# Whole graph-attention diffusion kernel with residual layernorm: hand-synchronised five-engine pipeline over 16 graphs, split float32r matmuls, two-deep buffers

A Trainium2 kernel in raw Bass, reviewed for correctness before it was run.

## The reference

~~~python
import numpy as np
import jax
import jax.numpy as jnp
def _softmax(x, axis=-1):
    return jax.nn.softmax(x, axis=axis)
def _gelu(x):
    return jax.nn.gelu(x, approximate=True)
def _silu(x):
    return jax.nn.silu(x)
def _sigmoid(x):
    return jax.nn.sigmoid(x)
def _layernorm(x, axis=-1, eps=1e-05):
    m = jnp.mean(x, axis=axis, keepdims=True)
    v = jnp.var(x, axis=axis, keepdims=True)
    return (x - m) / jnp.sqrt(v + eps)
def _scatter_add(tgt, idx, src, axis=0):
    return tgt.at[idx].add(src)
def _segment_sum(src, seg, n):
    return jax.ops.segment_sum(src, seg, n)
kernel_name = 'mk_adj_resnorm_d1_adj_r2_3b1262'
def setup_inputs(seed: int=0):
    np.random.seed(seed)
    _w = jnp.asarray
    def _rec_inputs():
        import jax
        import jax.numpy as jnp
        _gk = jax.random.key(seed)
        x = -0.0002928 + 1 * jax.random.normal(jax.random.fold_in(_gk, 1), (16, 512, 256), jnp.float32)
        _w = (1.0 + jnp.arange(512, dtype=jnp.float32)) ** (-0.5)
        _w = _w / _w.mean()
        _pij = jnp.clip(0.015625 * _w[:, None] * _w[None, :], 0.0, 1.0)
        _a = jax.random.uniform(jax.random.fold_in(_gk, 2), (16, 512, 512)) < _pij
        _a = jnp.logical_or(_a, jnp.swapaxes(_a, -1, -2))
        _a = jnp.logical_or(_a, jnp.eye(512, dtype=bool))
        _af = _a.astype(jnp.float32)
        _af = _af * jax.random.uniform(jax.random.fold_in(_gk, 3), (16, 512, 512), jnp.float32, 0.05, 1)
        adj = _af
        return (x, adj)
    x, adj = _rec_inputs()
    def _L0_gnn_setup():
        import jax, jax.numpy as jnp
        import numpy as np
        B, N, DIN, DOUT, K = (4, 1024, 256, 256, 3)
        key = jax.random.key(seed)
        ks = jax.random.split(key, 8)
        X = jax.random.normal(ks[0], (B, N, DIN), dtype=jnp.float32)
        A = jax.random.uniform(ks[1], (B, N, N), dtype=jnp.float32)
        Wv = jax.random.normal(ks[2], (DIN, DOUT), dtype=jnp.float32) * 0.02
        bv = jax.random.normal(ks[3], (DOUT,), dtype=jnp.float32) * 0.02
        aw = jax.random.normal(ks[4], (2 * DOUT, 1), dtype=jnp.float32) * 0.05
        ab = jax.random.normal(ks[5], (1,), dtype=jnp.float32) * 0.05
        Wk = jax.random.normal(ks[6], (K, DIN, DOUT), dtype=jnp.float32) * 0.02
        bk = jax.random.normal(ks[7], (K, DOUT), dtype=jnp.float32) * 0.02
        return {'X': X, 'A': A, 'Wv': Wv, 'bv': bv, 'aw': aw, 'ab': ab, 'Wk': Wk, 'bk': bk}
    _L0_gnn_all = _L0_gnn_setup()
    _L0_gnn_in = {k: v for k, v in _L0_gnn_all.items() if k in ('Wv', 'bv', 'aw', 'ab', 'Wk', 'bk')}
    del _L0_gnn_all
    return {'x': x, 'adj': adj, 'L0_gnn_Wv': _L0_gnn_in['Wv'], 'L0_gnn_bv': _L0_gnn_in['bv'], 'L0_gnn_aw': _L0_gnn_in['aw'], 'L0_gnn_ab': _L0_gnn_in['ab'], 'L0_gnn_Wk': _L0_gnn_in['Wk'], 'L0_gnn_bk': _L0_gnn_in['bk']}
def reference(x, adj, L0_gnn_Wv, L0_gnn_bv, L0_gnn_aw, L0_gnn_ab, L0_gnn_Wk, L0_gnn_bk):
    import jax
    import jax.numpy as jnp
    def _L0_gnn_ref(X, A, Wv, bv, aw, ab, Wk, bk):
        import jax, jax.numpy as jnp
        import numpy as np
        B, N, DIN, DOUT, K = (4, 1024, 256, 256, 3)
        d = Wv.shape[1]
        Xw = X @ Wv + bv
        sj = Xw @ aw[:d, 0]
        si = Xw @ aw[d:, 0]
        e = jax.nn.leaky_relu(sj[:, None, :] + si[:, :, None] + ab[0], negative_slope=0.2)
        alpha_matrix = A * jnp.exp(e)
        transition = alpha_matrix / (jnp.sum(alpha_matrix, axis=-1, keepdims=True) + 1e-12)
        H = jnp.zeros(X.shape[:-1] + (d,), dtype=X.dtype)
        Xk = X
        for k in range(Wk.shape[0]):
            H = H + Xk @ Wk[k] + bk[k]
            Xk = jnp.einsum('bij,bjd->bid', transition, Xk)
        return jax.nn.relu(H)
    x = _layernorm(x + _L0_gnn_ref(x, adj, L0_gnn_Wv, L0_gnn_bv, L0_gnn_aw, L0_gnn_ab, L0_gnn_Wk, L0_gnn_bk), axis=-1)
    return x
_drawn_inputs = setup_inputs
def setup_inputs(seed=0):
    import zlib
    import numpy as np
    out = dict(_drawn_inputs(seed))
    spreads = {}
    factors = {'L0_gnn_Wv': 4.355, 'L0_gnn_bv': 23.591, 'L0_gnn_aw': 4.428}
    for name, (base, spread) in spreads.items():
        noise = np.random.default_rng([zlib.crc32(name.encode()), seed]).standard_normal(out[name].shape)
        drawn = base * np.exp(spread * noise) if base else spread * noise
        out[name] = jnp.asarray(drawn.astype(out[name].dtype))
    for name, factor in factors.items():
        out[name] = (out[name] * factor).astype(out[name].dtype)
    return out
~~~

## The kernel

A first version; none has passed the check yet.

The kernel computes the three-step attention diffusion, ReLU, residual and layernorm for 16 graphs of 512 nodes. It factors exp(leaky_relu(s)) into exp(0.2s)·max(1, exp(0.8s)), so the row factor cancels in the normalisation and the column factor is folded into the projected features. All projections are taken before diffusion, and each large matmul is done as three float32r products of high and low parts. The engines run a software pipeline, with the next graph's projections and attention matrix built beside the current graph's second application, ordered by monotonic semaphores that advance four per graph.

~~~python
from contextlib import ExitStack
import concourse.bass as bass
from concourse import mybir
ALU = mybir.AluOpType
ACT = mybir.ActivationFunctionType
F32 = mybir.dt.float32
F32R = mybir.dt.float32r
P = 128
ROWSUM_EPS = 1e-12
LN_EPS = 1e-5
PAR = 2
def build(nc, xT, adjT, x, Wv, bv, aw, ab, Wk, bk, out):
    G, N, D = x.shape
    NB = N // P
    KB = D // P
    STEPS = Wk.shape[0]
    assert NB == 4 and KB == 2 and STEPS == 3 and G % 2 == 0
    WA = 2 * D
    WB = D + 2
    SJ, SI = D, D + 1
    U1 = D + 2
    PAIR = NB // 2
    xT_of = xT.rearrange("(q u) p k n -> q u p k n", u=PAR)
    adjT_of = adjT.rearrange("(q u) p b n -> q u p b n", u=PAR)
    x_of = x.rearrange("(q u) (p b) d -> q u p (b d)", u=PAR, b=NB)
    out_of = out.rearrange("(q u) (p b) d -> q u p (b d)", u=PAR, b=NB)
    def done(g4, n):
        return g4 + n
    with ExitStack() as ctx:
        def sb(name, shape, dt=F32):
            return ctx.enter_context(nc.sbuf_tensor(name, shape, dt))
        def ps(name, shape):
            return ctx.enter_context(nc.psum_tensor(name, shape, F32))
        def sem(name):
            return ctx.enter_context(nc.semaphore(name))
        w_raw = sb("w_raw", [P, KB, WA + WB])
        w_hi = sb("w_hi", [P, KB, WA + WB], F32R)
        w_lo = sb("w_lo", [P, KB, WA + WB], F32R)
        wv = sb("wv", [P, KB, D])
        aw_row = sb("aw_row", [P, 2, D])
        bv_row = sb("bv_row", [P, D])
        bk_row = sb("bk_row", [P, STEPS, D])
        ab_col = sb("ab_col", [P, 1])
        aw_sum = sb("aw_sum", [P, D])
        b01_row = sb("b01_row", [P, D])
        product = sb("product", [P, 5, D])
        c_col = sb("c_col", [P, 1])
        bias_row = sb("bias_row", [P, WB])
        ident = sb("ident", [P, P])
        xT_in = [sb(f"xT_in{u}", [P, KB, N]) for u in range(PAR)]
        adj_in = [sb(f"adj_in{u}", [P, NB, N]) for u in range(PAR)]
        x_in = [sb(f"x_in{u}", [P, NB, D]) for u in range(PAR)]
        xT_hi = [sb(f"xT_hi{u}", [P, KB, N], F32R) for u in range(PAR)]
        xT_lo = [sb(f"xT_lo{u}", [P, KB, N], F32R) for u in range(PAR)]
        g0s = [sb(f"g0s{u}", [P, NB, WB]) for u in range(PAR)]
        g1 = [sb(f"g1_{u}", [P, NB, D]) for u in range(PAR)]
        factors = [sb(f"factors{u}", [P, NB, 2]) for u in range(PAR)]
        g2_hi = [sb(f"g2_hi{u}", [P, NB, U1], F32R) for u in range(PAR)]
        g2_lo = [sb(f"g2_lo{u}", [P, NB, U1], F32R) for u in range(PAR)]
        alpha = sb("alpha", [P, NB, N])
        al_hi = [sb(f"al_hi{u}", [P, NB, N], F32R) for u in range(PAR)]
        al_lo = [sb(f"al_lo{u}", [P, NB, N], F32R) for u in range(PAR)]
        denom = sb("denom", [P, NB])
        rcp = [sb(f"rcp{u}", [P, NB]) for u in range(PAR)]
        rcp_f = sb("rcp_f", [P, NB])
        v = sb("v", [P, NB, D])
        v_hi = sb("v_hi", [P, NB, D], F32R)
        v_lo = sb("v_lo", [P, NB, D], F32R)
        h = sb("h", [P, NB, D])
        y = sb("y", [P, NB, D])
        stats = sb("stats", [P, NB, 6])
        mean_gap = sb("mean_gap", [P, NB])
        mean_sum = sb("mean_sum", [P, NB])
        dev_sum = sb("dev_sum", [P, NB])
        gap_dev = sb("gap_dev", [P, NB])
        var = sb("var", [P, NB])
        minus_half = sb("minus_half", [P, PAIR])
        var_eps = sb("var_eps", [P, NB])
        minus_mean = sb("minus_mean", [P, NB])
        rstd = sb("rstd", [P, NB])
        shift = sb("shift", [P, NB])
        res = [sb(f"res{u}", [P, NB, D]) for u in range(PAR)]
        ps_a = ps("ps_a", [P, 2, WA])
        ps_b = ps("ps_b", [P, 512])
        ps_z = ps("ps_z", [P, N])
        ps_u = ps("ps_u", [P, NB, 512])
        w_loaded = sem("w_loaded")
        small_loaded = sem("small_loaded")
        xT_loaded = [sem(f"xT_loaded{u}") for u in range(PAR)]
        adj_loaded = [sem(f"adj_loaded{u}") for u in range(PAR)]
        x_loaded = [sem(f"x_loaded{u}") for u in range(PAR)]
        stored = [sem(f"stored{u}") for u in range(PAR)]
        zeroed = sem("zeroed")
        ident_ready = sem("ident_ready")
        setup = sem("setup")
        w_hi_ready = sem("w_hi_ready")
        w_ready = sem("w_ready")
        xh_ready = sem("xh_ready")
        x_split = sem("x_split")
        wa_done = sem("wa_done")
        wb_done = sem("wb_done")
        g1_ready = sem("g1_ready")
        g2_ready = sem("g2_ready")
        g0s_ready = sem("g0s_ready")
        z_done = sem("z_done")
        factors_done = sem("factors_done")
        fh_ready = sem("fh_ready")
        f_ready = sem("f_ready")
        rcpf_done = sem("rcpf_done")
        exp_done = sem("exp_done")
        alpha_done = sem("alpha_done")
        alh_ready = sem("alh_ready")
        al_ready = sem("al_ready")
        t1_done = sem("t1_done")
        denom_done = sem("denom_done")
        rcp_done = sem("rcp_done")
        v_done = sem("v_done")
        vh_ready = sem("vh_ready")
        v_ready = sem("v_ready")
        t2_done = sem("t2_done")
        h_done = sem("h_done")
        y_done = sem("y_done")
        stats_done = sem("stats_done")
        parts_done = sem("parts_done")
        gap_done = sem("gap_done")
        minus_done = sem("minus_done")
        eps_done = sem("eps_done")
        var_done = sem("var_done")
        mean_done = sem("mean_done")
        rstd_done = sem("rstd_done")
        norm_ready = sem("norm_ready")
        res_ready = sem("res_ready")
        SMALL = 16 * 5
        block = ctx.enter_context(nc.Block())
        LOOPED = 4 * (G - 2)
        @block.sync
        def _(sp):
            def load_xT(q, u, first=False):
                if not first:
                    sp.wait_ge(x_split, done(8 * q + 4 * u, -4))
                sp.dma_start(xT_in[u][:, :, :], xT_of[q, u]).then_inc(xT_loaded[u], 16)
            def load_adj(q, u, first=False):
                if not first:
                    sp.wait_ge(alpha_done, done(8 * q + 4 * u, -4))
                sp.dma_start(adj_in[u][:, :, :], adjT_of[q, u]).then_inc(adj_loaded[u], 16)
            def load_x(q, u, first=False):
                if not first:
                    sp.wait_ge(y_done, done(8 * q + 4 * u, -4))
                sp.dma_start(x_in[u][:, :, :].rearrange("p b d -> p (b d)"), x_of[q, u]).then_inc(x_loaded[u], 16)
            sp.dma_start(wv[:, :, :], Wv.rearrange("(k p) n -> p k n", p=P)).then_inc(small_loaded, 16)
            sp.dma_start(aw_row[:, :, :].rearrange("p a d -> p (a d)"),
                         aw.rearrange("n a -> a n").partition_broadcast(P)).then_inc(small_loaded, 16)
            load_xT(0, 0, first=True)
            sp.dma_start(w_raw[:, :, WA:WA + D], Wk[0].rearrange("(k p) n -> p k n", p=P)).then_inc(w_loaded, 16)
            sp.dma_start(bv_row[:, :], bv.partition_broadcast(P)).then_inc(small_loaded, 16)
            sp.dma_start(ab_col[:, :], ab.partition_broadcast(P)).then_inc(small_loaded, 16)
            sp.dma_start(bk_row[:, :, :], bk.partition_broadcast(P)).then_inc(small_loaded, 16)
            for k in range(1, STEPS):
                sp.dma_start(w_raw[:, :, (k - 1) * D:k * D], Wk[k].rearrange("(k p) n -> p k n", p=P))\
                    .then_inc(w_loaded, 16)
            load_adj(0, 0, first=True)
            load_xT(0, 1, first=True)
            load_adj(0, 1, first=True)
            for u in range(PAR):
                load_xT(1, u)
                load_adj(1, u)
                load_x(0, u, first=True)
            with sp.Fori(2, G // PAR, 1) as q:
                for u in range(PAR):
                    load_xT(q, u)
                    load_adj(q, u)
                    load_x(q - 1, u)
            for u in range(PAR):
                load_x(G // PAR - 1, u)
        @block.gpsimd
        def _(pool):
            nc.gpsimd.memset(ident[:, :], 0.0).then_inc(zeroed, 1)
            pool.wait_ge(zeroed, 1)
            nc.gpsimd.affine_select(out=ident[:, :], in_=ident[:, :], compare_op=ALU.not_equal, fill=1.0, base=0,
                                    pattern=[[-1, P]], channel_multiplier=1).then_inc(ident_ready, 1)
            nc.gpsimd.memset(minus_half[:, :], -0.5).then_inc(zeroed, 1)
            pool.wait_ge(zeroed, 2)
            def norm(g4, half):
                rows = slice(2 * half, 2 * half + 2)
                n = done(g4, 2 * half + 2)
                pool.wait_ge(mean_done, n)
                nc.gpsimd.tensor_scalar(minus_mean[:, rows], mean_sum[:, rows], -0.5, None, ALU.mult)\
                    .then_inc(minus_done, 2)
                pool.wait_ge(var_done, n)
                nc.gpsimd.tensor_scalar(var_eps[:, rows], var[:, rows], LN_EPS, None, ALU.add).then_inc(eps_done, 2)
                if half == 0:
                    pool.wait_ge(res_ready, g4)
                pool.wait_ge(eps_done, n)
                nc.gpsimd.tensor_tensor(rstd[:, rows], var_eps[:, rows], minus_half[:, :], ALU.pow)\
                    .then_inc(rstd_done, 2)
                pool.wait_ge(minus_done, n)
                pool.wait_ge(rstd_done, n)
                nc.gpsimd.tensor_tensor(shift[:, rows], minus_mean[:, rows], rstd[:, rows], ALU.mult)\
                    .then_inc(norm_ready, 2)
            with pool.Fori(0, 4 * G, 4) as g4:
                norm(g4, 0)
                norm(g4, 1)
        @block.tensor
        def _(pe):
            def products_a(g4, u):
                pe.wait_ge(x_split, done(g4, 4))
                for b in range(NB):
                    if b >= 2 or not isinstance(g4, int) or g4 >= 4:
                        pe.wait_ge(g2_ready, done(g4, b - 1))
                    rows = slice(b * P, (b + 1) * P)
                    for k in range(KB):
                        bank = ps_a[:, b % 2, :]
                        nc.tensor.matmul(bank, xT_hi[u][:, k, rows], w_hi[:, k, 0:WA], start=k == 0, stop=False)
                        nc.tensor.matmul(bank, xT_hi[u][:, k, rows], w_lo[:, k, 0:WA], start=False, stop=False)
                        last = nc.tensor.matmul(bank, xT_lo[u][:, k, rows], w_hi[:, k, 0:WA], start=False,
                                                stop=k == KB - 1)
                    last.then_inc(wa_done, 1)
            def products_b(g4, u, b):
                if b == 0:
                    pe.wait_ge(x_split, done(g4, 4))
                if not isinstance(g4, int) or g4 + b > 0:
                    pe.wait_ge(g0s_ready, done(g4, b))
                rows = slice(b * P, (b + 1) * P)
                for k in range(KB):
                    bank = ps_b[:, 0:WB]
                    cols = slice(WA, WA + WB)
                    nc.tensor.matmul(bank, xT_hi[u][:, k, rows], w_hi[:, k, cols], start=k == 0, stop=False)
                    nc.tensor.matmul(bank, xT_hi[u][:, k, rows], w_lo[:, k, cols], start=False, stop=False)
                    last = nc.tensor.matmul(bank, xT_lo[u][:, k, rows], w_hi[:, k, cols], start=False,
                                            stop=k == KB - 1)
                last.then_inc(wb_done, 1)
            def spread_si(g4, u):
                pe.wait_ge(g0s_ready, done(g4, 4))
                if not isinstance(g4, int) or g4 > 0:
                    pe.wait_ge(exp_done, g4)
                for b in range(NB):
                    last = nc.tensor.transpose(ps_z[:, b * P:(b + 1) * P],
                                               g0s[u][:, b, SI:SI + 1].to_broadcast([P, P]), ident[:, :])
                last.then_inc(z_done, 4)
            def apply_1(g4, u, b):
                if b == 0:
                    pe.wait_ge(al_ready, done(g4, 4))
                    pe.wait_ge(g2_ready, done(g4, 4))
                    pe.wait_ge(f_ready, done(g4, 4))
                if not isinstance(g4, int) or g4 > 0:
                    pe.wait_ge(h_done, done(g4, b - 3))
                cols = slice(b * P, (b + 1) * P)
                for j in range(NB):
                    nc.tensor.matmul(ps_u[:, b, 0:U1], al_hi[u][:, j, cols], g2_hi[u][:, j, :], start=j == 0,
                                     stop=False)
                    nc.tensor.matmul(ps_u[:, b, 0:U1], al_hi[u][:, j, cols], g2_lo[u][:, j, :], start=False,
                                     stop=False)
                    last = nc.tensor.matmul(ps_u[:, b, 0:U1], al_lo[u][:, j, cols], g2_hi[u][:, j, :], start=False,
                                            stop=j == NB - 1)
                last.then_inc(t1_done, 1)
            def apply_2(g4, u, b):
                if b == 0:
                    pe.wait_ge(v_ready, done(g4, 4))
                cols = slice(b * P, (b + 1) * P)
                for j in range(NB):
                    nc.tensor.matmul(ps_u[:, b, 0:D], al_hi[u][:, j, cols], v_hi[:, j, :], start=j == 0, stop=False)
                    nc.tensor.matmul(ps_u[:, b, 0:D], al_hi[u][:, j, cols], v_lo[:, j, :], start=False, stop=False)
                    last = nc.tensor.matmul(ps_u[:, b, 0:D], al_lo[u][:, j, cols], v_hi[:, j, :], start=False,
                                            stop=j == NB - 1)
                last.then_inc(t2_done, 1)
            pe.wait_ge(w_ready, 1)
            for b in range(NB):
                products_b(0, 0, b)
            pe.wait_ge(ident_ready, 1)
            spread_si(0, 0)
            pe.wait_ge(w_ready, 2)
            products_a(0, 0)
            for b in range(NB):
                products_b(4, 1, b)
            spread_si(4, 1)
            for b in range(NB):
                apply_1(0, 0, b)
            with pe.Fori(0, LOOPED, 8) as pair4:
                for u in range(PAR):
                    g4 = pair4 + 4 * u
                    products_a(g4 + 4, 1 - u)
                    for b in range(NB):
                        apply_2(g4, u, b)
                        products_b(g4 + 8, u, b)
                    apply_1(g4 + 4, 1 - u, 0)
                    spread_si(g4 + 8, u)
                    for b in range(1, NB):
                        apply_1(g4 + 4, 1 - u, b)
            products_a(LOOPED + 4, 1)
            for b in range(NB):
                apply_2(LOOPED, 0, b)
            for b in range(NB):
                apply_1(LOOPED + 4, 1, b)
            for b in range(NB):
                apply_2(LOOPED + 4, 1, b)
        @block.scalar
        def _(act):
            def split_x(g4, u, loads):
                act.wait_ge(xT_loaded[u], loads)
                if not isinstance(g4, int) or g4 >= 8:
                    act.wait_ge(wa_done, done(g4, -4))
                nc.scalar.activation(xT_hi[u][:, :, :], xT_in[u][:, :, :], ACT.Copy).then_inc(xh_ready, 4)
            def leave_a(g4, u, b):
                act.wait_ge(wa_done, done(g4, b + 1))
                if b == 0 and (not isinstance(g4, int) or g4 >= 8):
                    act.wait_ge(t1_done, done(g4, -4))
                    act.wait_ge(v_done, done(g4, -4))
                f = factors[u][:, b, 0:1]
                nc.scalar.activation(g2_hi[u][:, b, 0:D], ps_a[:, b % 2, D:WA], ACT.Copy, scale=f)
                nc.scalar.activation(g1[u][:, b, :], ps_a[:, b % 2, 0:D], ACT.Copy, scale=f).then_inc(g1_ready, 1)
            def factor(g4, u):
                act.wait_ge(g0s_ready, done(g4, 4))
                if not isinstance(g4, int) or g4 >= 8:
                    act.wait_ge(v_done, done(g4, -4))
                nc.scalar.activation(factors[u][:, :, :], g0s[u][:, :, D:WB], ACT.Exp, scale=0.25)\
                    .then_inc(factors_done, 4)
                act.wait_ge(factors_done, done(g4, 4))
                nc.scalar.activation(g2_hi[u][:, :, D:U1], factors[u][:, :, :], ACT.Copy).then_inc(fh_ready, 4)
            def exponential(g4, u, b):
                if b == 0:
                    act.wait_ge(z_done, done(g4, 4))
                    if not isinstance(g4, int) or g4 > 0:
                        act.wait_ge(al_ready, g4)
                nc.scalar.activation(alpha[:, b, :], ps_z[:, :], ACT.Exp, scale=-1.0, bias=g0s[u][:, b, SJ:SJ + 1])\
                    .then_inc(exp_done, 1)
            def alpha_high(g4, u, half):
                act.wait_ge(alpha_done, done(g4, 2 * half + 2))
                if half == 0 and (not isinstance(g4, int) or g4 >= 8):
                    act.wait_ge(t2_done, done(g4, -4))
                rows = slice(2 * half, 2 * half + 2)
                nc.scalar.activation(al_hi[u][:, rows, :], alpha[:, rows, :], ACT.Copy).then_inc(alh_ready, 2)
            def v_high(g4, half):
                act.wait_ge(v_done, done(g4, 2 * half + 2))
                if half == 0 and (not isinstance(g4, int) or g4 > 0):
                    act.wait_ge(t2_done, g4)
                rows = slice(2 * half, 2 * half + 2)
                nc.scalar.activation(v_hi[:, rows, :], v[:, rows, :], ACT.Copy).then_inc(vh_ready, 2)
            def normalise(g4, u, half, stores):
                act.wait_ge(norm_ready, done(g4, 2 * half + 2))
                if half == 0:
                    act.wait_ge(stored[u], stores)
                for b in range(2 * half, 2 * half + 2):
                    nc.scalar.activation(res[u][:, b, :], y[:, b, :], ACT.Identity, bias=shift[:, b:b + 1],
                                         scale=rstd[:, b:b + 1]).then_inc(res_ready, 1)
            def store(q, g4, u):
                act.wait_ge(res_ready, done(g4, 4))
                act.dma_start(out_of[q, u], res[u][:, :, :].rearrange("p b d -> p (b d)")).then_inc(stored[u], 16)
            split_x(0, 0, 16)
            act.wait_ge(setup, 4)
            act.wait_ge(w_loaded, 16 * STEPS)
            nc.scalar.activation(w_hi[:, :, WA:], w_raw[:, :, WA:], ACT.Copy).then_inc(w_hi_ready, 1)
            nc.scalar.activation(w_hi[:, :, 0:WA], w_raw[:, :, 0:WA], ACT.Copy).then_inc(w_hi_ready, 1)
            factor(0, 0)
            for b in range(NB):
                exponential(0, 0, b)
            leave_a(0, 0, 0)
            leave_a(0, 0, 1)
            split_x(4, 1, 16)
            leave_a(0, 0, 2)
            alpha_high(0, 0, 0)
            leave_a(0, 0, 3)
            alpha_high(0, 0, 1)
            def step(q, g4, u, follow, xT_loads, stores):
                if follow >= 1:
                    factor(g4 + 4, 1 - u)
                v_high(g4, 0)
                v_high(g4, 1)
                if follow >= 1:
                    leave_a(g4 + 4, 1 - u, 0)
                    exponential(g4 + 4, 1 - u, 0)
                    leave_a(g4 + 4, 1 - u, 1)
                if follow >= 2:
                    split_x(g4 + 8, u, xT_loads)
                if follow >= 1:
                    leave_a(g4 + 4, 1 - u, 2)
                    exponential(g4 + 4, 1 - u, 1)
                    leave_a(g4 + 4, 1 - u, 3)
                    exponential(g4 + 4, 1 - u, 2)
                    exponential(g4 + 4, 1 - u, 3)
                    alpha_high(g4 + 4, 1 - u, 0)
                    alpha_high(g4 + 4, 1 - u, 1)
                normalise(g4, u, 0, stores)
                normalise(g4, u, 1, stores)
                store(q, g4, u)
            with act.Fori(0, G // PAR - 1, 1) as q:
                for u in range(PAR):
                    step(q, 8 * q + 4 * u, u, 2, 16 * q + 32, 16 * q)
            step(G // PAR - 1, LOOPED, 0, 1, 0, 8 * (G - 2))
            step(G // PAR - 1, LOOPED + 4, 1, 0, 0, 8 * (G - 2))
            for u in range(PAR):
                act.wait_ge(stored[u], 8 * G)
        @block.vector
        def _(dve):
            def split_x(g4, u):
                dve.wait_ge(xh_ready, done(g4, 4))
                nc.vector.tensor_tensor(xT_lo[u][:, :, :], xT_in[u][:, :, :], xT_hi[u][:, :, :].bitcast(F32),
                                        ALU.subtract).then_inc(x_split, 4)
            def leave_b(g4, u, b):
                dve.wait_ge(wb_done, done(g4, b + 1))
                if not isinstance(g4, int) or g4 >= 8:
                    dve.wait_ge(h_done, done(g4, b - 7))
                nc.vector.tensor_tensor(g0s[u][:, b, :], ps_b[:, 0:WB], bias_row[:, :], ALU.add)\
                    .then_inc(g0s_ready, 1)
            def g2_low(g4, u, b):
                dve.wait_ge(g1_ready, done(g4, b + 1))
                nc.vector.scalar_tensor_tensor(g2_lo[u][:, b, 0:D], ps_a[:, b % 2, D:WA], factors[u][:, b, 0:1],
                                               g2_hi[u][:, b, 0:D].bitcast(F32), ALU.mult, ALU.subtract)\
                    .then_inc(g2_ready, 1)
            def f_low(g4, u):
                dve.wait_ge(fh_ready, done(g4, 4))
                nc.vector.tensor_tensor(g2_lo[u][:, :, D:U1], factors[u][:, :, :],
                                        g2_hi[u][:, :, D:U1].bitcast(F32), ALU.subtract).then_inc(f_ready, 4)
            def times_adj(g4, u, half, loads):
                dve.wait_ge(exp_done, done(g4, 2 * half + 2))
                if half == 0:
                    dve.wait_ge(adj_loaded[u], loads)
                two = alpha[:, 2 * half:2 * half + 2, :]
                nc.vector.scalar_tensor_tensor(two, two, 1.0, adj_in[u][:, 2 * half:2 * half + 2, :], ALU.max,
                                               ALU.mult)\
                    .then_inc(alpha_done, 2)
            def alpha_low(g4, u, half):
                dve.wait_ge(alh_ready, done(g4, 2 * half + 2))
                rows = slice(2 * half, 2 * half + 2)
                nc.vector.tensor_tensor(al_lo[u][:, rows, :], alpha[:, rows, :], al_hi[u][:, rows, :].bitcast(F32),
                                        ALU.subtract).then_inc(al_ready, 2)
            def combine(g4, u, half):
                rows = slice(2 * half, 2 * half + 2)
                dve.wait_ge(t1_done, done(g4, 2 * half + 2))
                nc.vector.scalar_tensor_tensor(denom[:, rows], factors[u][:, rows, 1], ROWSUM_EPS, ps_u[:, rows, D],
                                               ALU.mult, ALU.add)\
                    .then_inc(denom_done, 2)
                dve.wait_ge(denom_done, done(g4, 2 * half + 2))
                nc.vector.reciprocal(rcp[u][:, rows], denom[:, rows]).then_inc(rcp_done, 2)
                dve.wait_ge(rcp_done, done(g4, 2 * half + 2))
                nc.vector.tensor_tensor(rcp_f[:, rows], rcp[u][:, rows], factors[u][:, rows, 0], ALU.mult)\
                    .then_inc(rcpf_done, 2)
                dve.wait_ge(rcpf_done, done(g4, 2 * half + 2))
                for b in range(2 * half, 2 * half + 2):
                    nc.vector.scalar_tensor_tensor(v[:, b, :], ps_u[:, b, 0:D], rcp_f[:, b:b + 1], g1[u][:, b, :],
                                                   ALU.mult, ALU.add).then_inc(v_done, 1)
            def v_low(g4, half):
                dve.wait_ge(vh_ready, done(g4, 2 * half + 2))
                rows = slice(2 * half, 2 * half + 2)
                nc.vector.tensor_tensor(v_lo[:, rows, :], v[:, rows, :], v_hi[:, rows, :].bitcast(F32),
                                        ALU.subtract).then_inc(v_ready, 2)
            def hidden(g4, u, b):
                dve.wait_ge(t2_done, done(g4, b + 1))
                nc.vector.scalar_tensor_tensor(h[:, b, :], ps_u[:, b, 0:D], rcp[u][:, b:b + 1], g0s[u][:, b, 0:D],
                                               ALU.mult, ALU.add).then_inc(h_done, 1)
            def residual(g4, u, half, loads):
                rows = slice(2 * half, 2 * half + 2)
                n = done(g4, 2 * half + 2)
                dve.wait_ge(h_done, n)
                if half == 0:
                    dve.wait_ge(x_loaded[u], loads)
                    dve.wait_ge(res_ready, g4)
                nc.vector.scalar_tensor_tensor(y[:, rows, :], h[:, rows, :], 0.0, x_in[u][:, rows, :],
                                               ALU.max, ALU.add).then_inc(y_done, 2)
                dve.wait_ge(y_done, n)
                for b in range(2 * half, 2 * half + 2):
                    nc.vector.bn_stats(stats[:, b, :], y[:, b, :]).then_inc(stats_done, 1)
                dve.wait_ge(stats_done, n)
                if half == 0:
                    dve.wait_ge(norm_ready, g4)
                even_mean, odd_mean = stats[:, rows, 1], stats[:, rows, 4]
                even_dev, odd_dev = stats[:, rows, 2], stats[:, rows, 5]
                nc.vector.tensor_tensor(mean_gap[:, rows], even_mean, odd_mean, ALU.subtract).then_inc(parts_done, 2)
                nc.vector.tensor_tensor(dev_sum[:, rows], even_dev, odd_dev, ALU.add).then_inc(parts_done, 2)
                nc.vector.tensor_tensor(mean_sum[:, rows], even_mean, odd_mean, ALU.add).then_inc(mean_done, 2)
                dve.wait_ge(parts_done, 2 * g4 + 4 * half + 4)
                nc.vector.scalar_tensor_tensor(gap_dev[:, rows], mean_gap[:, rows], 0.25, mean_gap[:, rows],
                                               ALU.mult, ALU.mult).then_inc(gap_done, 2)
                dve.wait_ge(gap_done, n)
                nc.vector.scalar_tensor_tensor(var[:, rows], dev_sum[:, rows], 1.0 / D, gap_dev[:, rows],
                                               ALU.mult, ALU.add).then_inc(var_done, 2)
            nc.vector.memset(bias_row[:, SI:SI + 1], 0.0)
            dve.wait_ge(small_loaded, SMALL)
            for k in range(KB):
                for a in range(2):
                    nc.vector.tensor_tensor_reduce(out=product[:, 2 * k + a, :], in0=wv[:, k, :], in1=aw_row[:, a, :],
                                                   scale=0.8 if a == 0 else -0.8, scalar=0.0, op0=ALU.mult, op1=ALU.add,
                                                   accum_out=w_raw[:, k, WA + D + a:WA + D + a + 1])\
                        .then_inc(setup, 1)
            dve.wait_ge(w_hi_ready, 1)
            nc.vector.tensor_tensor(w_lo[:, :, WA:], w_raw[:, :, WA:], w_hi[:, :, WA:].bitcast(F32), ALU.subtract)\
                .then_inc(w_ready, 1)
            split_x(0, 0)
            nc.vector.tensor_tensor(aw_sum[:, :], aw_row[:, 0, :], aw_row[:, 1, :], ALU.add).then_inc(setup, 1)
            nc.vector.tensor_tensor(b01_row[:, :], bk_row[:, 0, :], bk_row[:, 1, :], ALU.add).then_inc(setup, 1)
            dve.wait_ge(setup, 6)
            nc.vector.tensor_tensor_reduce(out=product[:, 4, :], in0=bv_row[:, :], in1=aw_sum[:, :], scale=0.8,
                                           scalar=0.0, op0=ALU.mult, op1=ALU.add, accum_out=c_col[:, :])\
                .then_inc(setup, 1)
            nc.vector.tensor_tensor(bias_row[:, 0:D], b01_row[:, :], bk_row[:, 2, :], ALU.add).then_inc(setup, 1)
            dve.wait_ge(setup, 8)
            nc.vector.scalar_tensor_tensor(bias_row[:, SJ:SJ + 1], ab_col[:, :], 0.8, c_col[:, :], ALU.mult, ALU.add)\
                .then_inc(setup, 1)
            dve.wait_ge(setup, 9)
            leave_b(0, 0, 0)
            leave_b(0, 0, 1)
            leave_b(0, 0, 2)
            leave_b(0, 0, 3)
            dve.wait_ge(w_hi_ready, 2)
            nc.vector.tensor_tensor(w_lo[:, :, 0:WA], w_raw[:, :, 0:WA], w_hi[:, :, 0:WA].bitcast(F32), ALU.subtract)\
                .then_inc(w_ready, 1)
            f_low(0, 0)
            g2_low(0, 0, 0)
            g2_low(0, 0, 1)
            times_adj(0, 0, 0, 16)
            split_x(4, 1)
            g2_low(0, 0, 2)
            times_adj(0, 0, 1, 16)
            g2_low(0, 0, 3)
            alpha_low(0, 0, 0)
            alpha_low(0, 0, 1)
            for b in range(NB):
                leave_b(4, 1, b)
            combine(0, 0, 0)
            combine(0, 0, 1)
            def step(g4, u, follow, x_loads, adj_loads):
                if follow >= 1:
                    f_low(g4 + 4, 1 - u)
                v_low(g4, 0)
                if follow >= 1:
                    g2_low(g4 + 4, 1 - u, 0)
                v_low(g4, 1)
                if follow >= 1:
                    g2_low(g4 + 4, 1 - u, 1)
                if follow >= 2:
                    split_x(g4 + 8, u)
                if follow >= 1:
                    g2_low(g4 + 4, 1 - u, 2)
                    g2_low(g4 + 4, 1 - u, 3)
                    times_adj(g4 + 4, 1 - u, 0, adj_loads)
                hidden(g4, u, 0)
                if follow >= 2:
                    leave_b(g4 + 8, u, 0)
                if follow >= 1:
                    times_adj(g4 + 4, 1 - u, 1, adj_loads)
                hidden(g4, u, 1)
                if follow >= 2:
                    leave_b(g4 + 8, u, 1)
                if follow >= 1:
                    alpha_low(g4 + 4, 1 - u, 0)
                    alpha_low(g4 + 4, 1 - u, 1)
                else:
                    residual(g4, u, 0, x_loads)
                hidden(g4, u, 2)
                if follow >= 2:
                    leave_b(g4 + 8, u, 2)
                hidden(g4, u, 3)
                if follow >= 2:
                    leave_b(g4 + 8, u, 3)
                if follow >= 1:
                    residual(g4, u, 0, x_loads)
                residual(g4, u, 1, x_loads)
                if follow >= 1:
                    combine(g4 + 4, 1 - u, 0)
                    combine(g4 + 4, 1 - u, 1)
            with dve.Fori(0, LOOPED, 8) as pair4:
                for u in range(PAR):
                    step(pair4 + 4 * u, u, 2, 2 * pair4 + 16, 2 * pair4 + 16 * (1 + u))
            step(LOOPED, 0, 1, 8 * G, 8 * G)
            step(LOOPED + 4, 1, 0, 8 * G, 8 * G)
def kernel(x, adj, L0_gnn_Wv, L0_gnn_bv, L0_gnn_aw, L0_gnn_ab, L0_gnn_Wk, L0_gnn_bk):
    import numpy as np
    import concourse.bacc as bacc
    from concourse.bass_utils import run_bass_kernel_spmd
    x, adj = np.asarray(x), np.asarray(adj)
    G, N, D = x.shape
    NB, KB = N // P, D // P
    xT = np.ascontiguousarray(x.reshape(G, P, NB, KB, P).transpose(0, 4, 3, 2, 1)).reshape(G, P, KB, N)
    adjT = np.ascontiguousarray(adj.reshape(G, P, NB, P, NB).transpose(0, 3, 4, 2, 1)).reshape(G, P, NB, N)
    arrays = {"xT": xT, "adjT": adjT, "x": x, "Wv": L0_gnn_Wv, "bv": L0_gnn_bv, "aw": L0_gnn_aw, "ab": L0_gnn_ab,
              "Wk": L0_gnn_Wk, "bk": L0_gnn_bk}
    arrays = {k: np.ascontiguousarray(a) for k, a in arrays.items()}
    nc = bacc.Bacc("TRN2", target_bir_lowering=False, num_devices=1)
    ins = [nc.dram_tensor(f"{k}_dram", a.shape, mybir.dt.from_np(a.dtype), kind="ExternalInput").ap()
           for k, a in arrays.items()]
    out = nc.dram_tensor("out_dram", x.shape, F32, kind="ExternalOutput").ap()
    build(nc, *ins, out)
    r = run_bass_kernel_spmd(nc, [{f"{k}_dram": a for k, a in arrays.items()}], core_ids=[0])
    return r.results[0]["out_dram"]
~~~

## The check

The check is the build for the chip, then a run in the instruction-level simulator with its race detector on. The run must end, and the outputs must be finite and agree with the reference within bounds. The ways it can end:

A. it passes
B. a data race: two accesses to the same memory (SBUF, PSUM or DRAM) that nothing orders, a PSUM bank conflict among them
C. a semaphore race: a wait that different increments can meet, or an increment or clear that is not ordered with a wait and can change what the wait sees
D. deadlock or hang: instructions wait on each other for ever, whether the build finds the cycle, the simulator stops, or the run times out
E. NaN or inf turns up in an output or on the way
F. wrong values: finite, but they differ from the reference by more than the check allows
G. a read of memory that was never written or still holds another tile's data, or an access out of bounds
H. the build refuses the kernel: no space, an operand or instruction that the hardware rules do not allow, or a check of the builder such as low-precision accumulation
I. the chip stops the program with an error

## The review, before the run

Write g for the graph and g4 = 4g.

**PSUM.** `ps_a` takes 2 banks, `ps_b` 1, `ps_z` 1 and `ps_u` 4, which is exactly eight.
- `ps_a`: `pe.wait_ge(g2_ready, done(g4, b - 1))` covers the previous user of bank b%2, also across graphs. For b=0 it needs g4-1, which is block 2 of g-1. ScalarE's two reads end before `g1_ready`, so VectorE never shares the bank with it.
- `ps_b`: `g0s_ready >= g4+b` means every earlier evacuation is done.
- `ps_z`: `exp_done >= g4` precedes the next transposes.
- `ps_u`: `h_done >= g4+b-3` is `hidden(g-1, b)`. `apply_2` waits for `v_ready`, which follows all of `combine`'s reads.

Only one accumulation group is open in a bank at a time.

**Two-deep SBUF buffers.**
- `xT_hi[u]` is rewritten after `wa_done >= 4(g-1)`. `products_b(g-2)` came earlier on TensorE, and its result was already seen through `g0s_ready`.
- `g2_hi`, `g1` and `factors` wait on `t1_done` and `v_done` of g-2.
- `al_hi` waits on `t2_done` of g-2, and `al_lo` inherits that through `alh_ready`.
- `g0s[u]` is rewritten after `hidden(g-2, b)`. Exponentials and transposes of g-2 are already behind VectorE through `exp_done`.

**Single buffers.** `alpha` waits `al_ready >= g4`. `v` is rewritten after `v_low` saw both `vh_ready` steps. `v_hi` waits `t2_done >= g4`. `y`, `rstd` and `shift` wait `res_ready >= g4`. `mean_sum` and `var` wait `norm_ready >= g4`.

**Counts.** The loop runs seven trips for graphs 0–13, with 14 and 15 in the tail. At q, `x_loads` is 16q+16, `adj_loads` is 16q+16 for u=0 and 16q+32 for u=1, and `xT_loads` is 16q+32. All match the load issued; the tail's 128 is eight loads. `parts_done` advances 8 per graph against `2 * g4 + 4 * half + 4`. `setup` reaches 4, 6, 8, 9 as waited, and increments past 4 come only after `w_hi_ready`. `small_loaded` is five DMAs, 80.

**Deadlock.** In a step, `products_b(g+2, b+1)` needs `leave_b(g+2, b)`, which follows `hidden(g, b)` on VectorE, and TensorE issues `apply_2(g, b)` first. `times_adj(g+1, 1)` needs exponentials behind `leave_a` 3, which needs `g2_low` 1, already passed. SP's `load_adj(g+2)` before `load_x(g)` needs only `times_adj(g)` from step g-1. The prologue order also closes.

**Same-engine dependencies.** `denom`, `rcp`, `rcp_f`, `y`, `stats`, the gap terms and `factors` all have explicit waits. The `bias_row` memset and the `g2_hi` write carry no increment, but a later instruction on the same in-order engine does.

**Layout and numerics.** Node p·4+b is used consistently in `xT`, `adjT`, `x` and `out`. The broadcast transpose puts -0.8·si along the free axis, and `scale=-1.0` restores the sign. The epsilon is scaled by exp(-0.2·si), which is right. The variance merge dev/256 + gap²/4 is right if `bn_stats` gives sums of squared deviations. Scores near 40 give about e^32, so nothing overflows, and the adjacency diagonal keeps `denom` positive. Column D+1 of `g2` is written by `factor` and `f_low`.

**Space.** About 188 KB per partition, under the roughly 208 KiB that the Trainium skill's SBUF page calls usable.

**Build.** This deserves the least trust. `aw.rearrange("n a -> a n").partition_broadcast(P)` may have shape [128, 1, 512] against a [128, 512] destination, so it relies on the DMA builder accepting a unit dimension. The zero-stride `to_broadcast([P, P])` operand of the transpose, Pool's `ALU.pow` and compute increments of 2 and 4 also rely on the builder. Nothing shown refuses them outright, though the skill's overview gives compute increments as 1.

Chances: A 64%, B 7%, C 3%, D 4%, E 2%, F 5%, G 2%, H 11%, I 2%.

Forecast: A

## The result

The version passed the check.

## Why

The check passed on the build, the run's end, the race detector and the bounds. Only that verdict is shown. What follows is read from the code, and every slip named is not run.

**PSUM reuse.** The eight banks are full, so every reuse must be ordered by some wait.
- In `ps_u`, bank b is rewritten by `apply_1(g)` after `pe.wait_ge(h_done, done(g4, b - 3))`. That is 4(g-1)+b+1, the count at which `hidden(g-1, b)` has ended. With `b - 4`, in the tail TensorE could write bank 2 or 3 while VectorE still reads it; in the loop the `g0s_ready` waits of `products_b` and `spread_si` before it already imply that `hidden(g-1, b)` has ended.
- `apply_2` overwrites the same bank within the graph. `v_ready` orders it, since `v_low` follows `v_high`, which waits on `v_done`, the last read in `combine`.
- In `ps_a`, `pe.wait_ge(g2_ready, done(g4, b - 1))` names block b-2, the bank's previous user. `g2_low` waits on `g1_ready`, so ScalarE's two reads are over by then. For b=0 the count 4g-1 reaches block 2 of the graph before.

**Parity buffers.** `times_adj` works one graph ahead of its step, and for u=1 that graph belongs to the next pair, so the two parities need different counts. `2 * pair4 + 16 * (1 + u)` gives 16q+16 for u=0 (graph 2q+1, load q+1 of buffer 1). It gives 16q+32 for u=1 (graph 2q+2, load q+2 of buffer 0). Without the u term, the second wait would already be met by graph 2q's load.

**Single buffers shared by engines.** `y` is rewritten after `dve.wait_ge(res_ready, g4)`, and `alpha` after `act.wait_ge(al_ready, g4)`. `rstd` waits on Pool's `pool.wait_ge(res_ready, g4)`, and `shift` follows it through `rstd_done`. `v_lo` has no wait of its own on TensorE. It relies on `vh_ready`, which ScalarE raises only after `t2_done` has reached g4.

**Statistics.** Each half adds 4 to `parts_done`, so a graph adds 8 and the wait `2 * g4 + 4 * half + 4` is exact. With `n` in its place, graph 1's first half would wait for 6 when 8 had already been counted, and no semaphore would then order `gap_dev`'s read of `mean_gap` after its write.

**Progress.** TensorE issues `apply_2(g4, u, b)` before `products_b(g4 + 8, u, b)`. VectorE runs `hidden(g4, u, b)` before `leave_b(g4 + 8, u, b)`. The two orders agree, so neither waits on work behind its own wait. `spread_si(g+2)` needs `leave_b(g+2, 3)` and, through `exp_done`, the exponentials of g+1, and neither needs anything from the `apply_1` blocks after it. VectorE reaches `combine(g+1)` only after that point.

**Numbers.** The identity is exp(leaky(s)) = exp(0.2s)·max(1, exp(0.8s)). The row factor cancels, and the epsilon is multiplied by exp(-0.2·si) to match. `g1` and `v` both carry exp(0.2·sj), so the second application needs no further scaling. Each `_lo` tile is computed as the value minus the stored `_hi`, so the high part's rounding is carried rather than lost.

**Builder questions.** The pass shows that the build took the `aw` broadcast, the zero-stride transpose operand, Pool's `ALU.pow` and increments of 2 and 4.

**Not settled.** No error figures are shown, so the margin is unknown. No run with a wait or a low part removed is shown, so which of them are necessary rests on reading alone.

## On a chip

The Trainium skill's page on ScalarE's activation LUTs reports a measured `exp` error of up to 165 ULP, and nothing shown says how closely the simulator models that or the rounding of float32r. Whether a chip honours compute increments of 2 and 4, and what accuracy Pool's `ALU.pow` has there, nothing shown settles.

## The review in hindsight

The forecast was right. It was decided by turning each wait into a graph and a block, for example "`h_done >= g4+b-3` is `hidden(g-1, b)`", and by counting the load semaphores for both parities.

The 11% on the build went to forms the review had flagged without finding a rule against them, and the build accepted them all. One numeric step was left conditional: the variance merge "is right if `bn_stats` gives sums of squared deviations". The pass supports that layout, as wrong slots would probably have put the normalised output out of bounds.

The one real gap is in the deadlock paragraph. It traces `leave_b`, `times_adj` and `load_adj`, but not `spread_si(g+2)`, which TensorE issues between `apply_1` blocks 0 and 1 and which waits on VectorE. Nor does it trace the ring through `residual`, Pool's `norm` and ScalarE's `normalise`. Both close: the first needs `leave_b(g+2, 3)` and the exponentials of g+1, and in the second the waits that close the ring name earlier graphs. The paragraph did not show it.

## What to carry to other kernels

In a hand-synchronised pipeline, rewrite every wait as "which graph, which block, which engine" and compare that with the last use of the bytes on each engine that touches them. Do it separately for each parity and for the first and last trips. Where a buffer has no wait of its own, name the chain that covers it, as `vh_ready` covers `v_lo` here. For deadlock, list each engine's program order, and check every wait that sits between two pieces of work another engine needs.
